# A change to a kernel

A Trainium2 kernel in raw Bass. Each change is traced through the code before it is run; then its result is given, and at the end why.

## The inputs

From the reference program:

~~~python
kernel_name = 'mk_flamingo_gated_d4_seqx_r8_63cf46'
~~~

The reference program's inputs, by name, type and shape:

~~~text
x: float32 [4, 256, 128]
ctx_1024: float32 [4, 1601, 128]
ctxb_2048x8: float32 [4, 1601, 8]
mask_1x1xSxS2_bk1: bool [1, 1, 256, 1601]
g_xattn: float32 [4]
g_ffn: float32 [4]
L0_xattn_Wq: float32 [128, 128]
L0_xattn_bq: float32 [128]
L0_xattn_Wk: float32 [128, 128]
L0_xattn_bk: float32 [128]
L0_xattn_Wv: float32 [128, 128]
L0_xattn_bv: float32 [128]
L0_xattn_Wo: float32 [128, 128]
L0_xattn_bo: float32 [128]
L0_ffn_W_fc: float32 [512, 128]
L0_ffn_ln_w: float32 [512]
L0_ffn_ln_b: float32 [512]
L0_ffn_W_proj: float32 [128, 512]
L1_xattn_q_w: float32 [128, 128]
L1_xattn_q_b: float32 [128]
L1_xattn_k_w: float32 [128, 128]
L1_xattn_k_b: float32 [128]
L1_xattn_v_w: float32 [128, 128]
L1_xattn_v_b: float32 [128]
L1_xattn_kg_w: float32 [128, 128]
L1_xattn_kg_b: float32 [128]
L1_xattn_vg_w: float32 [128, 128]
L1_xattn_vg_b: float32 [128]
L1_xattn_out_w: float32 [128, 128]
L1_xattn_out_b: float32 [128]
L1_xattn_gate: float32 []
L1_ffn_Wr: float32 [128, 8]
L1_ffn_W1: float32 [8, 128, 512]
L1_ffn_b1: float32 [8, 512]
L1_ffn_W2: float32 [8, 512, 128]
L1_ffn_b2: float32 [8, 128]
L2_xattn_wq: float32 [128, 128]
L2_xattn_wk: float32 [128, 128]
L2_xattn_wv: float32 [128, 128]
L2_xattn_wo: float32 [128, 128]
L2_ffn_w_freq_real: float32 [128, 128]
L2_ffn_w_freq_imag: float32 [128, 128]
L2_ffn_bias: float32 [128]
L3_xattn_Wq: float32 [128, 128]
L3_xattn_Wk: float32 [128, 128]
L3_xattn_Wv: float32 [128, 128]
L3_xattn_Wo: float32 [128, 128]
L3_ffn_gate_w: float32 [128, 8]
L3_ffn_gate_b: float32 [8]
L3_ffn_w1: float32 [8, 128, 256]
L3_ffn_b1: float32 [8, 256]
L3_ffn_w2: float32 [8, 256, 128]
L3_ffn_b2: float32 [8, 128]
~~~

## The kernel

This version passes the check below. Parts that the changes do not touch are left out, as marked.

~~~python
from contextlib import ExitStack
import concourse.bass as bass
from concourse import mybir
F32 = mybir.dt.float32
F16 = mybir.dt.float16
U8 = mybir.dt.uint8
ALU = mybir.AluOpType
ACT = mybir.ActivationFunctionType
AX = mybir.AxisListType
P = 128
B, S, D = 4, 256, 128
H, DH = 16, 8
S2 = 1601
TOK = B * S
NT = TOK // P
# ... lines 16 to 18 left out
PAUSE = 2
PAIRS = HG // 2
R = 32
KQ = 3 * DH
KM = KQ + 2
SCALE = 1.0 / DH ** 0.5
LN_EPS = 1e-5
# ... lines 26 to 31 stand in the diff
LKT = S // P
VW = D
E1, HID0, HID1, HID3 = 8, 512, 512, 256
def chunk_cols(nk):
    if nk == S2:
        w = S2 // 4
        return [(0, w + 1, 2), (2 * w + 1, w, 2)]
# ... lines 39 to 71 left out
        return [(k, None if k == self.turn else k - (k > self.turn)) for k in range(self.uses) if not (first and k == self.turn)]
def runs():
    out = []
    for layer, nk, mask in ((0, S2, False), (1, S, False), (1, S2, False), (2, S2, False), (3, S2, True)):
        out.append(Run(len(out), layer, nk, mask, out[-1] if out else None))
    return out
RUNS = runs()
LOCAL = 1
IN_DMAS = 16 * (1 + HG) // 2
FREE_SCORE, FREE_EXP, FREE_PT, FREE_PV = 2, 5, 2, 1
FREE_UP, FREE_HID, FREE_ACC = 4, 3, 8
ROUTE_V = [(3, 12, 0), (15, 24, 12)]
SQUARE = [("L0_xattn_Wq", 0), ("L0_xattn_Wk", 0), ("L0_xattn_Wv", 0), ("L0_xattn_Wo", 0),
          ("L1_xattn_q_w", 1), ("L1_xattn_k_w", 1), ("L1_xattn_v_w", 1), ("L1_xattn_kg_w", 1),
          ("L1_xattn_vg_w", 1), ("L1_xattn_out_w", 1),
          ("L2_xattn_wq", 1), ("L2_xattn_wk", 1), ("L2_xattn_wv", 1), ("L2_xattn_wo", 1),
          ("L3_xattn_Wq", 1), ("L3_xattn_Wk", 1), ("L3_xattn_Wv", 1), ("L3_xattn_Wo", 1)]
SQ = {n: i for i, (n, _) in enumerate(SQUARE)}
TURNED = [i for i, (_, t) in enumerate(SQUARE) if t]
COLS = [("L1_ffn_b1", 32), ("L3_ffn_b1", 16), ("L0_ffn_ln_w", 4), ("L0_ffn_ln_b", 4), ("L0_xattn_bq", 1),
        ("L0_xattn_bk", 1), ("L1_xattn_q_b", 1), ("L1_xattn_k_b", 1), ("L1_xattn_kg_b", 1)]
# ... lines 93 to 110 left out
BK = ["L0_xattn_bk", "L1_xattn_k_b", "L1_xattn_kg_b", None, None]
BV = ["L0_xattn_bv", "L1_xattn_v_b", "L1_xattn_vg_b", None, None]
BO = ["L0_xattn_bo", "L1_xattn_out_b", None, None]
def flamingo(nc, a, out, last=4.0):
    ctx = ExitStack()
    with ctx:
        def sb(name, shape, dt=F32):
            return ctx.enter_context(nc.sbuf_tensor(name, shape, dt))
        def sem(name):
            return ctx.enter_context(nc.semaphore(name))
# ... lines 121 to 124 left out
        xnT = sb("xnT", [P, TOK])
        wsq = sb("wsq", [P, len(SQUARE), D])
        ident = sb("ident", [P, P])
        ident16 = sb("ident16", [P, P], F16)
        mask_eye = sb("mask_eye", [P, P], F16)
# ... lines 130 to 135 left out
        k1c = sb("k1c", [P, 2, S2 + 1], F16)
        k2c = sb("k2c", [P, 2, S2 + 1], F16)
        v_all = sb("v_all", [P, B, KT, VW])
# ... lines 139 to 142 left out
        q1c = sb("q1c", [P, TOK], F16)
        q2c = sb("q2c", [P, TOK], F16)
        kp1 = [sb(f"kp1_{i}", [P, S2 + 1], F16) for i in range(2)]
        kp2 = [sb(f"kp2_{i}", [P, S2 + 1], F16) for i in range(2)]
        qp1 = [sb(f"qp1_{i}", [P, HG, S], F16) for i in range(2)]
        qp2 = [sb(f"qp2_{i}", [P, HG, S], F16) for i in range(2)]
# ... lines 149 to 154 left out
        m16 = [sb(f"m16_{i}", [P, QT, 2, HG], F16) for i in range(2)]
        ms = [sb(f"ms_{i}", [2 * HG, S], F16) for i in range(2)]
        mask01 = sb("mask01", [P, QT, S2], F16)
        mask_add = sb("mask_add", [P, QT, 4, S2 // 4 + 1], F16)
# ... lines 159 to 178 left out
        w_up = [sb(f"w_up_{i}", [P, HID1]) for i in range(2)]
        w_dn = [sb(f"w_dn_{i}", [P, 4, D]) for i in range(2)]
        b1_now = [sb(f"b1_now_{i}", [P, 4]) for i in range(2)]
# ... lines 182 to 184 left out
        lmax = sb("lmax", [P, NT])
        lex = sb("lex", [P, NT, E1])
        lsh = sb("lsh", [P, NT, E1])
        lsum = sb("lsum", [P, NT])
        lrec = sb("lrec", [P, NT])
        prob = sb("prob", [P, NT, E1])
        earlier = sb("earlier", [P, E1, E1])
# ... lines 192 to 197 stand in the diff
        early = early_mem[1][:, :, :, :].rearrange("p a b q -> p (a b q)")
        tern = early[:, 0:2 * HID0].rearrange("p (k d) -> p k d", k=2)
        tern_neg = early[:, 2 * HID0:4 * HID0].rearrange("p (k d) -> p k d", k=2)
        h0 = o_all[:, :, :].rearrange("p u q -> p (u q)").rearrange("p (t n) -> p t n", n=HID0)
        hT = [m[:, :, :, :].rearrange("p a b q -> p (a b q)").rearrange("p (c n) -> p c n", c=4) for m in early_mem]
        one16 = v_loc[:, :, :, :].rearrange("p b k d -> p (b k d)").bitcast(F16)[:, 0:S2]
        masked = [m.bitcast(F16)[:, 0:2 * (S2 // 4 + 1)].rearrange("p (z n) -> p z n", z=2)
                  for m in (wfcT[:, :], wprT[:, :, :].rearrange("p c d -> p (c d)"))]
        ctx_raw = o_all[:, :, :].rearrange("p u q -> p (u q)")[:, 0:2 * KT * D].rearrange(
            "p (b k d) -> p b k d", b=2, d=D)
        mask8 = kp1[1][:, 0:S2].bitcast(U8).rearrange("p (t n) -> p t n", t=QT)
        wfc_raw = kp1[0][:, 0:2 * HID0].bitcast(F32).rearrange("p (c d) -> p c d", d=D)
        wpr_raw = kp2[0][:, 0:2 * HID0].bitcast(F32)
        gate_in = kp2[1][:, 0:2 * B * KT * 8].bitcast(F32).rearrange("p (b k c) -> p b k c", b=B, k=KT)
# ... lines 212 to 217 stand in the diff
        pa = [ctx.enter_context(nc.psum_tensor(f"score_ring_{i}", [P, 2, 512], F32)) for i in range(2)]
        pe_ = [ctx.enter_context(nc.psum_tensor(f"exp_ring_{i}", [P, 512], F32)) for i in range(3)]
        po = ctx.enter_context(nc.psum_tensor("pv_bank", [P, 512], F32))
        PB = [pa[0][:, 0, :], pa[0][:, 1, :], pa[1][:, 0, :], pa[1][:, 1, :],
              pe_[0][:, :], pe_[1][:, :], pe_[2][:, :], po[:, :]]
        ctxT_d = dram("ctxT_d", [B, P, S2], F32)
        k_d = [dram(f"k_d{r.index}", [UNITS, P, r.nk], F16) for r in RUNS]
        q_d = [dram(f"q_d{l}", [UNITS, P, S], F16) for l in range(4)]
        ld_x, ld_w, ld_wt, ld_cols, ld_rows, ld_mask, ld_gate, ld_misc, ld_fc = [
            sem(n) for n in ("ld_x", "ld_w", "ld_wt", "ld_cols", "ld_rows", "ld_mask", "ld_gate", "ld_misc", "ld_fc")]
        consts = sem("consts")
        dconst = sem("dconst")
        padded0, padded = sem("padded0"), sem("padded")
        w_turned, w_kept = sem("w_turned"), sem("w_kept")
        prep_v = sem("prep_v")
        prep_a = sem("prep_a")
        prep_p = sem("prep_p")
        ctx_t, ctx_e = sem("ctx_t"), sem("ctx_e")
        prep_w, prep_p0, f_ve, f_rs, r_acc = [sem(n) for n in ("prep_w", "prep_p0", "f_ve", "f_rs", "r_acc")]
        ctx_in, ctx_out, c_ld, k_out, in1, in2, m_in, e_w = [
            [sem(f"{n}_{i}") for i in range(2)] for n in ("ctx_in", "ctx_out", "c_ld", "k_out", "in1", "in2", "m_in", "e_w")]
        ln_st, ln_mv, ln_ve, ln_rs, ln_xn, ln_t, ln_xt = [
            sem(n) for n in ("ln_st", "ln_mv", "ln_ve", "ln_rs", "ln_xn", "ln_t", "ln_xt")]
        q_ps, q_f, q_1, q_2, q_out, q_out2 = [sem(n) for n in ("q_ps", "q_f", "q_1", "q_2", "q_out", "q_out2")]
        k_ps, v_ps, k_1, k_2, v_ok = [sem(n) for n in ("k_ps", "v_ps", "k_1", "k_2", "v_ok")]
        lk_ps, lk_1, lk_2, lk_out, lv_ok = [sem(n) for n in ("lk_ps", "lk_1", "lk_2", "lk_out", "lv_ok")]
        score, score_free = sem("score"), sem("score_free")
        q_kept = sem("q_kept")
        mx_done, m_ok = sem("mx_done"), sem("m_ok")
        fill, exped = sem("fill"), sem("exped")
        pv, o_ok, vg_ok = sem("pv"), sem("o_ok"), sem("vg_ok")
        o_t, o_rec, o_inv, o_n, o_add, on_t, on_e, y_ps, y_t, x_ok = [
            sem(n) for n in ("o_t", "o_rec", "o_inv", "o_n", "o_add", "on_t", "on_e", "y_ps", "y_t", "x_ok")]
        f_up, f_act, f_st0, f_st, f_n, f_t, f_ht, f_dn, f_x = [
# ... lines 252 to 258 stand in the diff
        row = lambda name, n: spread[:, ROW[name or "zero"]:ROW[name or "zero"] + n]
        over = lambda ap, n: ap.unsqueeze(1).broadcast_to([P, n, ap.shape[-1]])
        parts = [l for l in range(4) if l < last]
        ffns = [l for l in range(4) if l + 0.5 < last]
        done = [r for r in RUNS if r.layer in parts]
        LN_T, LN_X = NT, 2
        def ln_at(layer, ffn):
            return 2 * layer + ffn
# ... lines 267 to 270 left out
        def _(sp):
# ... lines 272 to 300 left out
            for k, name in enumerate(("dft_cos", "dft_sin", "dft_nsin")):
# ... lines 302 to 308 left out
            def split_rows(dst, b, part):
                v = dst[4 * b:4 * b + 4].rearrange("g (i r) n -> (g i) r n", r=R)
                return v[:, DH * part:DH * part + DH, :]
# ... lines 312 to 356 left out
            def k_store(r, g, b):
                n = B * g + b
                sp.wait_ge(k_1, 4 * (n + 1))
                for part in (0, 2):
                    sp.dma_start(split_rows(k_d[r.index], b, part), k1c[:, b % 2, 0:S2]).then_inc(k_out[b % 2], 16)
                sp.wait_ge(k_2, 4 * (n + 1))
                sp.dma_start(split_rows(k_d[r.index], b, 1), k2c[:, b % 2, 0:S2]).then_inc(k_out[b % 2], 16)
            def q_store(l):
                sp.wait_ge(q_2, 2 * (l + 1))
                for b in range(B):
                    for part, src in ((0, q1c), (1, q1c), (2, q2c))[:2 if l else 3]:
                        sp.dma_start(split_rows(q_d[l], b, part), src[:, b * S:b * S + S]).then_inc(q_out, 16)
# ... lines 369 to 381 left out
            def loads(r):
                def maxima(n, par):
                    sp.dma_start(qp2[par][KQ:KQ + 2, :, :], ms[par][:, :]).then_inc(m_in[par], 16)
                def unit(n, par, p1=True, p2=True, first=False):
                    sp.wait_ge(q_kept, r.u0 + n + 1)
                    sp.sem_inc(passed_sp, 1)
# ... lines 388 to 397 left out
                with sp.Fori(0, (UNITS - 4) // 2) as t:
                    unit(2 * t + 1, 1)
                    unit(2 * t + 2, 0)
                unit(UNITS - 3, 1)
                unit(UNITS - 2, 0, p1=False)
                unit(UNITS - 1, 1, p1=False, p2=False)
            def experts(l, which, w_up_d, w_dn_d, hid):
                cc = hid // P
                with sp.Fori(0, E1 // 2) as t:
                    for k in range(2):
                        sp.wait_ge(e_dn, FREE_HID + 2 * E1 * which + 2 * (2 * t + k) - 2)
                        sp.dma_start(w_up[k][:, 0:hid], w_up_d[2 * t + k]).then_inc(e_w[k], 16)
                        sp.dma_start(w_dn[k][:, 0:cc, :],
                                     w_dn_d[2 * t + k].rearrange("(c p) d -> p c d", p=P)).then_inc(e_w[k], 16)
            for l in parts:
                for r in done:
                    if r.layer == l and not r.local:
                        k_prep(r)
                for r in done:
                    if r.layer == l:
                        if not r.local:
# ... lines 419 to 423 left out
                if l in ffns and l == 1:
                    experts(l, 0, a["L1_ffn_W1"], a["L1_ffn_W2"], HID1)
                if l in ffns and l == 3:
                    experts(l, 1, a["L3_ffn_w1"], a["L3_ffn_w2"], HID3)
            sp.wait_ge(x_ok, NT * len(parts) + NT * len(ffns))
            sp.dma_start(out.rearrange("b (t p) d -> p (b t) d", p=P), x[:, :, :]).then_inc(stored, 16)
            sp.wait_ge(stored, 16)
        @block.gpsimd
        def _(pool):
# ... lines 433 to 446 left out
            def weights(which):
                for i, (name, turned) in which:
                    dst = wraw[:, TURNED.index(i), :] if turned else wsq[:, i, :]
                    pool.dma_start(dst, a[name]).then_inc(ld_wt if turned else ld_w, 16)
            weights([w for w in enumerate(SQUARE) if not w[1][1]])
            def norm(s):
                for m in range(2):
                    half = slice(4 * m, 4 * m + 4)
                    pool.wait_ge(ln_mv, NT * s + 4 * m + 4)
                    pool.tensor_scalar(var_eps[:, half], mv[:, half, 1], LN_EPS, None, ALU.add).then_inc(ln_ve, 1)
                    pool.wait_ge(ln_ve, 2 * s + m + 1)
                    pool.tensor_tensor(rstd[:, half], var_eps[:, half], minus_half[:, half], ALU.pow).then_inc(ln_rs, 1)
            def local_store():
                pool.wait_ge(lk_2, 2)
                for b in range(B):
                    rows_ = k_d[LOCAL][4 * b:4 * b + 4].rearrange("g (i r) n -> (g i) r n", r=R)
                    for part, src in ((0, lk1), (2, lk1), (1, lk2)):
                        pool.dma_start(rows_[:, DH * part:DH * part + DH, :], src[:, b * S:b * S + S]
                                       ).then_inc(lk_out, 16)
            def expert_bias(which, hid, bcol):
                cc = hid // P
                biases = cols[:, COL[bcol]:COL[bcol] + E1 * cc].rearrange("p (e c) -> p e c", c=cc)
                with pool.Fori(0, E1 // 2) as t:
# ... lines 470 to 475 stand in the diff
                    pool.wait_ge(lv_ok, NT)
                else:
                    pool.wait_ge(v_ok, 4 * B * (r.ctx + 1))
                def copy(b, g, par):
                    src = v[:, b, :, R * g:R * g + R].rearrange("p k (j d) -> p k j d", d=DH)
                    if r.layer == 0:
                        pool.tensor_tensor(vg[par][:, :, :, 0:DH], src,
                                           gate[:, b, :].unsqueeze(2).unsqueeze(3).broadcast_to([P, KT, HG, DH]),
                                           ALU.mult).then_inc(vg_ok, 1)
# ... lines 485 to 493 left out
                with pool.Fori(1, B) as b:
# ... lines 495 to 497 left out
            for l in parts:
                norm(ln_at(l, 0))
                if l:
                    pool.wait_ge(q_2, 2 * (l + 1))
                    for b in range(B):
                        pool.dma_start(
                            q_d[l][4 * b:4 * b + 4].rearrange("g (i r) n -> (g i) r n", r=R)[:, 2 * DH:3 * DH, :],
                            q2c[:, b * S:b * S + S]).then_inc(q_out2, 16)
                if l == 1:
                    local_store()
                if l == 0:
                    weights([w for w in enumerate(SQUARE) if w[1][1]])
# ... lines 510 to 519 left out
                if l == 1:
                    pool.wait_ge(o_n, NT * 3)
                    pool.tensor_tensor(on[:, :, :], on[:, :, :], on_loc[:, :, :], ALU.add).then_inc(o_add, 1)
                if l in ffns:
                    norm(ln_at(l, 1))
                    if l in (1, 3):
                        expert_bias(l // 2, HID1 if l == 1 else HID3, "L1_ffn_b1" if l == 1 else "L3_ffn_b1")
                    if l == 0:
                        for m in range(2):
                            half = slice(4 * m, 4 * m + 4)
                            pool.wait_ge(f_st, 4 * (m + 1))
                            pool.tensor_scalar(var_eps[:, half], mv[:, half, 1], LN_EPS, None, ALU.add
# ... lines 532 to 536 left out
        def _(act):
            act.sem_inc(exped, FREE_EXP)
            act.sem_inc(o_ok, FREE_PV)
            act.sem_inc(e_act, FREE_UP)
# ... lines 541 to 544 left out
            def spread_vectors():
                act.wait_ge(prep_p, 1)
                act.activation(cols[:, :], PB[0][:, 0:NCOL], ACT.Copy).then_inc(prep_a, 1)
                act.wait_ge(prep_p, 2)
                act.activation(spread[:, 0:512], PB[1], ACT.Copy).then_inc(prep_a, 1)
                act.wait_ge(prep_p, 3)
                act.activation(spread[:, 512:NROW], PB[2][:, 0:NROW - 512], ACT.Copy).then_inc(prep_a, 1)
                act.wait_ge(prep_a, 3)
                act.activation(tg[:, :], spread[:, ROW["g_xattn"]:ROW["g_xattn"] + 8], ACT.Tanh).then_inc(prep_a, 1)
                act.activation(lgate[:, 0:1], row("L1_xattn_gate", 1), ACT.Exp, scale=-1.0).then_inc(prep_a, 1)
            def weights():
                for m in range(0, len(TURNED), 4):
                    k = min(4, len(TURNED) - m)
                    act.wait_ge(w_turned, m // 4 + 1)
                    act.activation(wsq[:, TURNED[m]:TURNED[m] + k, :], PB[m // 4][:, 0:k * D].rearrange(
                        "p (k d) -> p k d", k=k), ACT.Copy).then_inc(w_kept, 1)
                act.wait_ge(prep_v, 1)
                act.activation(gate_e[:, :, :], gate[:, :, :], ACT.Exp, scale=-10.0 / 8, bias=1.0).then_inc(prep_a, 1)
                act.wait_ge(prep_p, 4)
                act.activation(wfcT[:, :], PB[7], ACT.Copy).then_inc(prep_a, 1)
                act.wait_ge(prep_p, 5)
                act.activation(wprT[:, :, :], PB[4].rearrange("p (c d) -> p c d", c=4), ACT.Copy).then_inc(prep_a, 1)
                act.wait_ge(prep_p, 6)
                act.activation(a12[:, :, :], PB[5][:, 0:2 * D].rearrange("p (k d) -> p k d", k=2), ACT.Copy
                               ).then_inc(prep_a, 1)
                act.wait_ge(prep_p, 7)
                act.activation(mfreq[:, :], PB[6][:, 0:D], ACT.Copy, scale=1.0 / D).then_inc(prep_a, 1)
            def ctx_turned(b):
                if b >= 2:
                    act.wait_ge(ctx_out[b % 2], 16 * (b // 2))
                for m in range(4):
                    k = min(4 * P, S2 - m * 4 * P)
                    act.wait_ge(ctx_t, 4 * b + m + 1)
                    act.activation(ctxT[:, b % 2, m * 4 * P:m * 4 * P + k], PB[4 + m][:, 0:k], ACT.Copy
                                   ).then_inc(ctx_e, 1)
            def normT(s):
                for m in range(2):
                    act.wait_ge(ln_t, 2 * s + m + 1)
                    act.activation(xnT[:, m * 512:m * 512 + 512], PB[m], ACT.Copy).then_inc(ln_xt, 1)
            def k_split(r):
                g = r.ctx
                w = S2 // 4
                for b in range(B):
# ... lines 588 to 595 left out
                    for c in range(4):
                        lo = c * w + min(c, 1)
                        act.wait_ge(k_ps, 4 * n + c + 1)
                        act.activation(k1c[:, b % 2, lo:lo + w + (c == 0)], PB[c][:, 0:w + (c == 0)], ACT.Identity,
                                       bias=col(BK[r.index])).then_inc(k_1, 1)
            def q_split(l):
                for m in range(2):
# ... lines 603 to 605 left out
                    act.activation(q1c[:, m * 512:m * 512 + 512], qf[:, m * 512:m * 512 + 512], ACT.Copy
                                   ).then_inc(q_1, 1)
            def local_split():
                for m in range(2):
                    act.wait_ge(lk_ps, m + 1)
                    act.activation(lk1[:, m * 512:m * 512 + 512], PB[2 + m], ACT.Identity,
                                   bias=col(BK[LOCAL])).then_inc(lk_1, 1)
            def attention(r):
                def evac(n):
                    act.wait_ge(pv, FREE_PT + r.step0 + (n + 1) * r.kt)
                    act.activation(o_all[:, n, :], po[:, 0:S], ACT.Copy).then_inc(o_ok, 1)
# ... lines 617 to 630 left out
                with act.Fori(0, UNITS // 2 - 1) as t:
# ... lines 632 to 635 left out
            def post(l):
                for m in range(2):
                    act.wait_ge(on_t, 2 * l + m + 1)
                    act.activation(onT[:, m * 512:m * 512 + 512], PB[4 + m], ACT.Copy).then_inc(on_e, 1)
            def ffn0():
                for T in range(NT):
                    act.wait_ge(f_up, T + 1)
                    act.activation(h0[:, T, :], PB[2 + T % 4], ACT.Gelu).then_inc(f_act, 1)
                for m in range(2):
                    for c in range(4):
                        act.wait_ge(f_t, 4 * m + c + 1)
# ... lines 647 to 652 stand in the diff
                    act.wait_ge(r_ct, 2 * which + m + 1)
                    act.activation(combT[:, m * 512:m * 512 + 512], PB[2 + m][0:E1, :], ACT.Copy).then_inc(r_cc, 1)
            def experts(which, hid, func):
                cc = hid // P
                up0 = which and 2 * E1 * (HID1 // P)
                with act.Fori(0, E1 // 2) as t:
                    for k in range(2):
                        act.wait_ge(e_b, E1 * which + 2 * t + k + 1)
                        for hf in range(2):
# ... lines 662 to 668 stand in the diff
                normT(ln_at(l, 0))
                q_split(l)
                if l == 1:
                    local_split()
                for r in done:
                    if r.layer == l and not r.local:
                        k_split(r)
# ... lines 676 to 679 left out
                if l in ffns:
                    normT(ln_at(l, 1))
                    if l == 0:
                        ffn0()
                    if l == 1:
                        route(0)
                        experts(0, HID1, ACT.Gelu)
                    if l == 3:
                        route(1)
                        experts(1, HID3, ACT.Relu)
        @block.vector
        def _(dve):
# ... lines 692 to 695 left out
            dve.memset(v_all[:, :, FULL, :], 0.0).then_inc(dconst, 1)
            for m in qp1:
                dve.memset(m[:, :, :], 0.0).then_inc(dconst, 1)
            def weights():
                dve.wait_ge(dconst, 5)
                dve.wait_ge(ld_fc, 32)
                dve.tensor_reduce(wabs[:, 0:1], wfc_raw[:, :, :].rearrange("p c d -> p (c d)"), AX.X, ALU.add,
                                  apply_absolute_value=True).then_inc(prep_w, 1)
                dve.tensor_reduce(wabs[:, 1:2], wpr_raw[:, :], AX.X, ALU.add, apply_absolute_value=True).then_inc(prep_w, 1)
                dve.wait_ge(prep_p0, 1)
                half = 0.5 / (HID0 * D)
                dve.tensor_scalar(whalf[:, 0, :], PB[7][:, 0:2], half, 0.5e-6, ALU.mult, ALU.add).then_inc(prep_w, 1)
                dve.wait_ge(prep_w, 3)
                dve.tensor_scalar(whalf[:, 1, :], whalf[:, 0, :], -1.0, None, ALU.mult).then_inc(prep_w, 1)
                dve.wait_ge(prep_w, 4)
                for k, src in enumerate((wfc_raw[:, :, :].rearrange("p c d -> p (c d)"), wpr_raw[:, :])):
# ... lines 712 to 714 left out
                for k in range(2):
                    dve.tensor_tensor(tern[:, k, :], tern[:, k, :], tern_neg[:, k, :], ALU.subtract).then_inc(prep_w, 1)
                dve.wait_ge(ld_gate, 32 * B)
                dve.tensor_reduce(gate[:, :, :], gate_in[:, :, :, :], AX.X, ALU.add, apply_absolute_value=True
                                  ).then_inc(prep_v, 1)
                dve.wait_ge(prep_a, 6)
                dve.tensor_scalar(gate_e[:, :, :], gate_e[:, :, :], 1.0, None, ALU.add).then_inc(prep_v, 1)
                dve.wait_ge(prep_v, 2)
                dve.reciprocal(gate[:, :, :], gate_e[:, :, :]).then_inc(prep_v, 1)
                dve.tensor_scalar(lgate[:, 1:2], lgate[:, 0:1], 1.0, None, ALU.add).then_inc(prep_v, 1)
# ... lines 725 to 727 left out
                dve.tensor_scalar(lgate[:, 2:3], lgate[:, 0:1], -1.0, 1.0, ALU.mult, ALU.add).then_inc(prep_v, 1)
                dve.wait_ge(ld_mask, 16)
                dve.tensor_copy(mask01[:, :, :], mask8[:, :, :]).then_inc(prep_v, 1)
                for c, (lo, w, nb) in enumerate(chunk_cols(S2)):
                    for z in range(nb):
                        at = lo + z * (S2 // 4)
                        dve.tensor_scalar(mask_add[:, :, 2 * c + z, 0:w], mask8[:, :, at:at + w], -BIG, None, ALU.mult
                                          ).then_inc(prep_v, 1)
                dve.wait_ge(prep_v, 11)
            dve.sem_inc(score_free, FREE_SCORE)
            dve.sem_inc(e_acc, FREE_ACC)
            dve.wait_ge(ld_x, 16)
            def statistics(s, m):
                if s:
                    dve.wait_ge(x_ok, NT * (s - 1) + 4 * m + 4)
                for T in range(4 * m, 4 * m + 4):
                    dve.bn_stats(stats[:, T, :], x[:, T, :]).then_inc(ln_st, 1)
                for T in range(4 * m, 4 * m + 4):
                    dve.wait_ge(ln_st, NT * s + T + 1)
                    dve.bn_aggr(mv[:, T, :], stats[:, T, :]).then_inc(ln_mv, 1)
            def norm(s):
                for T in range(NT):
                    if T % 4 == 0:
                        dve.wait_ge(ln_rs, 2 * s + T // 4 + 1)
                    dve.tensor_scalar(xn[:, T, :], x[:, T, :], mv[:, T, 0:1], rstd[:, T:T + 1],
                                      ALU.subtract, ALU.mult).then_inc(ln_xn, 1)
            def k_split(r):
                g = r.ctx
                w = S2 // 4
                for b in range(B):
# ... lines 758 to 762 left out
                    for c in range(4):
# ... lines 764 to 766 left out
                        dve.scalar_tensor_tensor(out=k2c[:, b % 2, lo:hi], in0=PB[c][:, 0:hi - lo],
                                                 scalar=col(BK[r.index]), in1=k1c[:, b % 2, lo:hi],
                                                 op0=ALU.add, op1=ALU.subtract).then_inc(k_2, 1)
                    for c in range(4):
# ... lines 771 to 773 left out
                        dve.tensor_tensor(v_all[0:pr, b, 4 * c:4 * c + k, :],
                                          PB[4 + c][0:pr, 0:k * VW].rearrange("p (k d) -> p k d", k=k),
                                          row(BV[r.index], D)[0:pr].unsqueeze(1).broadcast_to([pr, k, D]),
                                          ALU.add).then_inc(v_ok, 1)
            def q_split(l):
                if l:
                    dve.wait_ge(q_2, 2 * l)
                for m in range(2):
                    sl = slice(m * 512, m * 512 + 512)
                    dve.wait_ge(q_ps, 2 * l + m + 1)
                    dve.tensor_scalar(qf[:, sl], PB[2 + m], col(BQ[l]), SCALE, ALU.add, ALU.mult).then_inc(q_f, 1)
                for m in range(2):
                    sl = slice(m * 512, m * 512 + 512)
                    dve.wait_ge(q_1, 2 * l + m + 1)
                    dve.tensor_tensor(q2c[:, sl], qf[:, sl], q1c[:, sl], ALU.subtract).then_inc(q_2, 1)
            def local_split():
                dve.wait_ge(padded, 16 * B * (len(RUNS) - 1))
                for m in range(2):
                    sl = slice(m * 512, m * 512 + 512)
                    dve.wait_ge(lk_1, m + 1)
                    dve.scalar_tensor_tensor(out=lk2[:, sl], in0=PB[2 + m], scalar=col(BK[LOCAL]),
                                             in1=lk1[:, sl], op0=ALU.add, op1=ALU.subtract).then_inc(lk_2, 1)
                for m in range(2):
                    dve.wait_ge(lk_ps, 3 + m)
                    dve.tensor_tensor(v_loc[:, 2 * m:2 * m + 2, :, :],
                                      PB[4 + m].rearrange("p (b k d) -> p b k d", b=2, k=2),
                                      row(BV[LOCAL], D).unsqueeze(1).unsqueeze(1).broadcast_to([P, 2, 2, D]),
                                      ALU.add).then_inc(lv_ok, 4)
            def attention(r):
                cpt = len(r.chunks)
                def piece(n, par, k, j, first):
# ... lines 805 to 809 left out
                    if r.mask:
                        dve.wait_ge(score_free, r.use(n, k, first) + (k != r.turn + 1))
                        dve.sem_inc(passed, 1)
                        dve.tensor_tensor_reduce(
                            out=masked[j % 2][:, :, 0:w], in0=src,
                            in1=mask_add[:, qt, 2 * c:2 * c + 2, 0:w],
                            scale=1.0, scalar=-3.0e38, op0=ALU.add, op1=ALU.max,
# ... lines 817 to 819 left out
                def split_maxima(n, par, first):
# ... lines 821 to 829 left out
                    dve.tensor_tensor(m16[par][:, :, 1, :], nmc[par][:, :, :], m16[par][:, :, 0, :],
                                      ALU.subtract).then_inc(m_ok, 1)
                def keep_rows(par, slot, use):
                    dve.wait_ge(score, use + 1)
                    dve.tensor_copy(ms[par][:, :], pa[slot][:, 0, :].bitcast(F16)[0:2 * HG, 0:S]
# ... lines 835 to 846 left out
                with dve.Fori(0, UNITS // 2 - 1) as t:
# ... lines 848 to 851 left out
            def heads_out(r):
                dst = on_loc if r.local else on
                bank = lambda T: PB[T % 4].rearrange("p (h c) -> p h c", c=R)
                for m in range(0, NT, 4):
# ... lines 856 to 862 left out
                    for T in range(m, m + 4):
                        dve.scalar_tensor_tensor(
                            out=dst[:, T, :].rearrange("p (h d) -> p h d", d=DH), in0=bank(T)[:, :, 0:DH], scalar=coef,
                            in1=rec[:, T, :].unsqueeze(2).broadcast_to([P, H, DH]), op0=ALU.mult, op1=ALU.mult
                            ).then_inc(o_n, 1)
            def residual(s, bank_of, bias, gate_col, ready, at, then):
                for m in range(2):
                    dve.wait_ge(ready, at + m + 1)
                    dve.tensor_tensor(ytmp[:, 4 * m:4 * m + 4, :], PB[bank_of + m].rearrange("p (k d) -> p k d", k=4),
                                      row(bias, D).unsqueeze(1).broadcast_to([P, 4, D]), ALU.add).then_inc(y_t, 1)
                    dve.wait_ge(y_t, 2 * s + m + 1)
                    dve.scalar_tensor_tensor(out=x[:, 4 * m:4 * m + 4, :], in0=ytmp[:, 4 * m:4 * m + 4, :],
                                             scalar=tg[:, gate_col:gate_col + 1], in1=x[:, 4 * m:4 * m + 4, :],
                                             op0=ALU.mult, op1=ALU.add).then_inc(x_ok, 4)
# ... lines 877 to 887 left out
                    scale_h(T)
            def scale_h(T):
                dve.wait_ge(f_rs, T // 4 + 1)
                dve.tensor_scalar(h0[:, T, :], h0[:, T, :], mv[:, T, 0:1], rstd[:, T:T + 1],
                                  ALU.subtract, ALU.mult).then_inc(f_n, 1)
            def route(which):
                cnt = [ROUTE_V[which][2]]
# ... lines 895 to 900 stand in the diff
                                        ).unsqueeze(1).broadcast_to([P, NT, E1]), ALU.add))
                dve.wait_ge(r_v, cnt[0])
                step(dve.tensor_reduce(lmax[:, :], lg[:, :, :], AX.X, ALU.max))
                dve.wait_ge(r_v, cnt[0])
                step(dve.tensor_tensor(lsh[:, :, :], lg[:, :, :], lmax[:, :].unsqueeze(2).broadcast_to([P, NT, E1]),
                                       ALU.subtract))
                assert cnt[0] == ROUTE_V[which][0]
                dve.wait_ge(r_a, which + 1)
                if which:
                    step(dve.tensor_reduce(lsum[:, :], lex[:, :, :], AX.X, ALU.add))
                    dve.wait_ge(r_v, cnt[0])
                    step(dve.reciprocal(lrec[:, :], lsum[:, :]))
                    dve.wait_ge(r_v, cnt[0])
                    step(dve.tensor_tensor(prob[:, :, :], lex[:, :, :],
                                           lrec[:, :].unsqueeze(2).broadcast_to([P, NT, E1]), ALU.mult))
                    dve.wait_ge(r_v, cnt[0])
                key = prob if which else lg
                val = prob if which else lex
# ... lines 919 to 922 left out
                dve.wait_ge(r_v, cnt[0])
                step(dve.tensor_tensor(tied[:, :, :, :], tied[:, :, :, :],
                                       earlier[:, :, :].unsqueeze(1).broadcast_to([P, NT, E1, E1]), ALU.mult))
                dve.wait_ge(r_v, cnt[0])
                step(dve.tensor_tensor(above[:, :, :, :], above[:, :, :, :], tied[:, :, :, :], ALU.add))
                dve.wait_ge(r_v, cnt[0])
                step(dve.tensor_reduce(rank[:, :, :], above[:, :, :, :], AX.X, ALU.add))
                dve.wait_ge(r_v, cnt[0])
                step(dve.scalar_tensor_tensor(out=(comb if which else chosen)[:, :, :], in0=rank[:, :, :], scalar=1.5,
                                              in1=val[:, :, :], op0=ALU.is_lt, op1=ALU.mult))
                dve.wait_ge(r_v, cnt[0])
                if not which:
                    step(dve.tensor_reduce(lsum[:, :], chosen[:, :, :], AX.X, ALU.add))
                    dve.wait_ge(r_v, cnt[0])
                    step(dve.reciprocal(lrec[:, :], lsum[:, :]))
                    dve.wait_ge(r_v, cnt[0])
# ... lines 939 to 962 stand in the diff
                    dve.scalar_tensor_tensor(out=x[:, 4 * m:4 * m + 4, :], in0=acc[:, 4 * m:4 * m + 4, :],
                                             scalar=tg[:, gate_col:gate_col + 1], in1=x[:, 4 * m:4 * m + 4, :],
                                             op0=ALU.mult, op1=ALU.add).then_inc(x_ok, 4)
                    if then is not None:
                        statistics(then, m)
            for m in range(2):
                statistics(0, m)
            n_res = 0
            for l in parts:
                norm(ln_at(l, 0))
# ... lines 973 to 982 left out
                residual(n_res, 6, BO[l], l, y_ps, 2 * l, ln_at(l, 1) if l in ffns else None)
                n_res += 1
                if l in ffns:
                    after = ln_at(l + 1, 0) if l + 1 in parts else None
                    norm(ln_at(l, 1))
                    if l == 0:
                        ffn0()
                        residual(n_res, 6, None, 4, f_dn, 0, after)
                        n_res += 1
                    if l == 2:
                        residual(n_res, 6, "L2_ffn_bias", 6, f_dn, 2, after)
# ... lines 994 to 1000 stand in the diff
            pe.wait_ge(consts, 12)
            pe.sem_inc(pv, FREE_PT)
            pe.sem_inc(e_dn, FREE_HID)
            def ctx_turn(b):
                pe.wait_ge(ctx_in[b % 2], 32 * (b // 2 + 1))
                for m in range(4):
# ... lines 1007 to 1087 left out
            def queries(l):
                for m in range(2):
                    pe.wait_ge(ln_xt, 2 * ln_at(l, 0) + m + 1)
                    pe.matmul(PB[2 + m], sq(WQ[l]), xnT[:, m * 512:m * 512 + 512], start=True, stop=True
                              ).then_inc(q_ps, 1)
            def local_kv():
                pe.wait_ge(q_f, 4)
                for m in range(2):
                    pe.matmul(PB[2 + m], sq(WK[LOCAL]), xnT[:, m * 512:m * 512 + 512], start=True, stop=True
                              ).then_inc(lk_ps, 1)
                for m in range(2):
                    for T in range(4 * m, 4 * m + 4):
                        ins = pe.matmul(PB[4 + m][:, (T % 4) * VW:(T % 4) * VW + VW], xnT[:, T * P:T * P + P],
# ... lines 1101 to 1104 left out
            def attention(r):
                cpt = len(r.chunks)
                def turn(par, slot, use):
                    pe.wait_ge(score_free, use + FREE_SCORE - 1)
                    for qt in range(QT):
                        ins = pe.transpose(pa[slot][:, 0, :].bitcast(F16)[0:2 * HG, qt * P:qt * P + P],
# ... lines 1111 to 1188 left out
                with pe.Fori(0, UNITS // 2 - 2) as t:
# ... lines 1190 to 1221 left out
            def ffn0():
                for T in range(NT):
                    if T % 4 == 0:
                        pe.wait_ge(ln_xt, 2 * ln_at(0, 1) + T // 4 + 1)
                    if T >= 4:
                        pe.wait_ge(f_act, T - 3)
                    pe.matmul(PB[2 + T % 4], xnT[:, T * P:T * P + P], wfcT[:, :], start=True, stop=True
# ... lines 1229 to 1239 left out
                for m in range(2):
                    for k in range(4):
                        for c in range(4):
                            pe.wait_ge(f_ht, 4 * m + c + 1)
                            ins = pe.matmul(PB[6 + m][:, k * D:k * D + D], hT[m][:, c, k * P:k * P + P],
                                            wprT[:, c, :], start=(c == 0), stop=(c == 3))
                    ins.then_inc(f_dn, 1)
            def ffn2():
                for T in range(NT):
                    if T % 4 == 0:
                        pe.wait_ge(ln_xt, 2 * ln_at(2, 1) + T // 4 + 1)
                    ins = pe.matmul(PB[6 + T // 4][:, (T % 4) * D:(T % 4) * D + D], xnT[:, T * P:T * P + P],
# ... lines 1252 to 1254 left out
            def route(which, l):
                for T in range(NT):
                    if T % 4 == 0:
                        pe.wait_ge(ln_xt, 2 * ln_at(l, 1) + T // 4 + 1)
                    ins = pe.matmul(PB[2][:, T * E1:T * E1 + E1], xnT[:, T * P:T * P + P], wr[:, which, :],
                                    start=True, stop=True)
                ins.then_inc(r_ps, 1)
                pe.wait_ge(r_v, ROUTE_V[which][1])
                for T in range(NT):
                    ins = pe.transpose(PB[2 + T // 4][0:E1, (T % 4) * P:(T % 4) * P + P], comb[:, T, :], ident[:, :])
                    if T % 4 == 3:
                        ins.then_inc(r_ct, 1)
                for T in range(NT):
                    if T % 4 == 0:
                        pe.wait_ge(r_cc, 2 * which + T // 4 + 1)
                    ins = pe.matmul(PB[6 + T // 4][:, (T % 4) * D:(T % 4) * D + D], combT[:, T * P:T * P + P],
                                    b2[:, which, :], start=True, stop=True)
                    if T % 4 == 3:
                        ins.then_inc(r_b, 1)
# ... lines 1274 to 1296 stand in the diff
            for l in parts:
                normT(ln_at(l, 0))
                queries(l)
                if l == 1:
                    local_kv()
                for r in done:
                    if r.layer == l and not r.local:
                        kv(r)
# ... lines 1305 to 1310 left out
                if l in ffns:
                    normT(ln_at(l, 1))
# ... lines 1313 to 1316 left out
                    if l in (1, 3):
                        route(l // 2, l)
                        experts(l // 2, HID1 if l == 1 else HID3)
# ... lines 1320 to 1342 left out
~~~

## The check

Each version is built for the chip and then run in the instruction-level simulator with its race detector on. The run must end, and the outputs must be finite and agree with the reference within bounds. A version can fail by a data race, a semaphore race, a deadlock, NaN or inf, wrong values, a read of memory that it has not written, or a refusal by the build. The simulator fills memory that was never written with NaN and refuses most reads of bytes that still belong to an earlier tile. The race detector takes semaphore waits and drains, with what follows from them, as order. Queue order serves between TensorE's matmuls and transposes, except in the row-tile case below; on another engine it does not order a compute instruction's write after an earlier compute instruction's read, whatever the distance. It also counts as data races, when nothing orders them, two engines on one PSUM bank and 32-partition quadrant, reads included; two matmuls from different row tiles of one tiling mode into one bank and quadrant; and two Pool instructions in which different Q7 cores both read or both write the same 16 partitions, the cores being counted from each operand's start partition. A wait on an engine's compute instruction covers its earlier compute instructions. Most reads of SBUF or PSUM bytes last written under another tensor's name are refused, padding included.

## Change 1, to the kernel above

~~~diff
--- before.py
+++ after.py
@@ -26,6 +26,8 @@
 BIG = 60000.0
 MIN_MAX = -30000.0
 TINY = 1e-30
+PRODUCTS = ((1, 0), (0, 0), (0, 1))
+WSCALE = 256.0
 FULL = S2 // P
 TAIL = S2 - FULL * P
 KT = FULL + 1
@@ -192,6 +194,7 @@
         rank = sb("rank", [P, NT, E1])
         chosen = sb("chosen", [P, NT, E1])
         comb = sb("comb", [P, NT, E1])
+        comb_s = sb("comb_s", [P, NT, E1])
         combT = sb("combT", [E1, TOK])
         early = early_mem[0][:, :, :, :].rearrange("p a b q -> p (a b q)")
         wraw = early[:, 0:len(TURNED) * D].rearrange("p (k d) -> p k d", d=D)
@@ -212,6 +215,13 @@
         above, tied = [k2c[:, i, 0:2 * NT * E1 * E1].bitcast(F32).rearrange("p (t e j) -> p t e j", t=NT, e=E1)
                        for i in range(2)]
         lk1, lk2 = [xn[:, 4 * i:4 * i + 4, :].rearrange("p t d -> p (t d)").bitcast(F16) for i in range(2)]
+        free16 = v_all[:, :, :, :].rearrange("p b k d -> p (b k d)").bitcast(F16)
+        hs = [[free16[:, (2 * i + part) * 4 * 512:(2 * i + part + 1) * 4 * 512].rearrange("p (c n) -> p c n", c=4)
+               for part in range(2)] for i in range(2)]
+        ws = [[[free16[:, (16 + 4 * i + 2 * k + part) * 512:(17 + 4 * i + 2 * k + part) * 512] for part in range(2)]
+               for k in range(2)] for i in range(2)]
+        wus, wds = ws
+        xs = [q1c, q2c]
         onT = qf
         acc = on
         ytmp = on_loc
@@ -252,7 +262,8 @@
             sem(n) for n in ("f_up", "f_act", "f_st0", "f_st", "f_n", "f_t", "f_ht", "f_dn", "f_x")]
         r_ps, r_v, r_a, r_ct, r_cc, r_b = [sem(n) for n in ("r_ps", "r_v", "r_a", "r_ct", "r_cc", "r_b")]
         e_up, e_act, e_dn, e_acc, e_b = [sem(n) for n in ("e_up", "e_act", "e_dn", "e_acc", "e_b")]
-        stored, passed, passed_sp = sem("stored"), sem("passed"), sem("passed_sp")
+        x_1, x_2, e_w1, e_w2, e_h2 = [sem(n) for n in ("x_1", "x_2", "e_w1", "e_w2", "e_h2")]
+        stored, passed, passed_sp, passed_p = [sem(n) for n in ("stored", "passed", "passed_sp", "passed_p")]
         block = ctx.enter_context(nc.Block())
         sq = lambda name: wsq[:, SQ[name], :]
         col = lambda name, k=0: cols[:, (COL[name] if name else ZCOL) + k:(COL[name] if name else ZCOL) + k + 1]
@@ -470,6 +481,12 @@
                     for k in range(2):
                         pool.wait_ge(e_dn, FREE_HID + 2 * E1 * which + 2 * (2 * t + k) - 2)
                         pool.tensor_copy(b1_now[k][:, 0:cc], biases[:, 2 * t + k, :]).then_inc(e_b, 1)
+                        pool.wait_ge(e_w[k], 16 * (E1 * which + 2 * t + 2))
+                        pool.sem_inc(passed_p, 1)
+                        pool.tensor_scalar(wus[k][0][:, 0:hid], w_up[k][:, 0:hid], WSCALE, None, ALU.mult
+                                           ).then_inc(e_w1, 1)
+                        pool.tensor_scalar(wds[k][0][:, 0:hid], w_dn[k][:, 0:cc, :].rearrange("p c d -> p (c d)"),
+                                           WSCALE, None, ALU.mult).then_inc(e_w1, 1)
             def unit_v(r):
                 v = v_loc if r.local else v_all
                 if r.local:
@@ -647,6 +664,10 @@
                         act.activation(hT[m][:, c, :], PB[c], ACT.Identity, scale=col("L0_ffn_ln_w", c),
                                        bias=col("L0_ffn_ln_b", c)).then_inc(f_ht, 1)
             def route(which):
+                for m in range(2):
+                    sl = slice(m * 512, m * 512 + 512)
+                    act.wait_ge(ln_xt, 2 * ln_at(2 * which + 1, 1) + m + 1)
+                    act.activation(xs[0][:, sl], xnT[:, sl], ACT.Copy).then_inc(x_1, 1)
                 act.wait_ge(r_v, ROUTE_V[which][0])
                 act.activation(lex[:, :, :], lsh[:, :, :], ACT.Exp).then_inc(r_a, 1)
                 for m in range(2):
@@ -662,7 +683,10 @@
                             act.wait_ge(e_dn, FREE_HID + 2 * E1 * which + 2 * (2 * t + k) + hf - 1)
                             for c in range(cc):
                                 act.wait_ge(e_up, up0 + (2 * t + k) * 2 * cc + hf * cc + c + 1)
-                                act.activation(hT[hf][:, c, :], PB[(hf * cc + c) % 4], func, bias=b1_now[k][:, c:c + 1]).then_inc(e_act, 1)
+                                act.activation(hT[hf][:, c, :], PB[(hf * cc + c) % 4], func,
+                                               bias=b1_now[k][:, c:c + 1], scale=1.0 / WSCALE)
+                                act.activation(hs[hf][0][:, c, :], PB[(hf * cc + c) % 4], func,
+                                               bias=b1_now[k][:, c:c + 1], scale=1.0 / WSCALE).then_inc(e_act, 1)
             ctx_turned(0)
             spread_vectors()
             for l in parts:
@@ -895,6 +919,10 @@
                 def step(ins, n=1):
                     ins.then_inc(r_v, 1)
                     cnt[0] += 1
+                for m in range(2):
+                    sl = slice(m * 512, m * 512 + 512)
+                    dve.wait_ge(x_1, 2 * which + m + 1)
+                    dve.tensor_tensor(xs[1][:, sl], xnT[:, sl], xs[0][:, sl], ALU.subtract).then_inc(x_2, 1)
                 dve.wait_ge(r_ps, which + 1)
                 step(dve.tensor_tensor(lg[:, :, :], PB[2][:, 0:NT * E1].rearrange("p (t e) -> p t e", e=E1),
                                        (row("L3_ffn_gate_b", E1) if which else row("zero", E1)
@@ -939,24 +967,46 @@
                     step(dve.tensor_tensor(comb[:, :, :], chosen[:, :, :],
                                            lrec[:, :].unsqueeze(2).broadcast_to([P, NT, E1]), ALU.mult))
                 assert cnt[0] == ROUTE_V[which][1], cnt
+                dve.tensor_scalar(comb_s[:, :, :], comb[:, :, :], 1.0 / WSCALE, None, ALU.mult).then_inc(r_acc, 1)
                 for m in range(2):
                     dve.wait_ge(r_b, 2 * which + m + 1)
                     dve.tensor_copy(acc[:, 4 * m:4 * m + 4, :], PB[6 + m].rearrange("p (k d) -> p k d", k=4)
                                     ).then_inc(r_acc, 1)
-            def experts(which):
-                dve.wait_ge(r_acc, 2 * which + 2)
-                by_expert = comb[:, :, :].rearrange("p t e -> p e t")
-                with dve.Fori(0, E1 // 2) as t:
-                    for k in range(2):
-                        for hf in range(2):
-                            q = 2 * E1 * which + 2 * (2 * t + k) + hf
-                            dve.wait_ge(e_dn, FREE_HID + q + 1)
-                            dve.wait_ge(e_acc, 4 * q + 4)
-                            for T in range(4):
-                                dve.scalar_tensor_tensor(
-                                    out=acc[:, 4 * hf + T, :], in0=PB[4 + hf][:, T * D:T * D + D],
-                                    scalar=by_expert[:, 2 * t + k, 4 * hf + T:4 * hf + T + 1], in1=acc[:, 4 * hf + T, :],
-                                    op0=ALU.mult, op1=ALU.add).then_inc(e_acc, 1)
+            def experts(which, hid):
+                cc = hid // P
+                act0 = which and 2 * E1 * (HID1 // P)
+                dve.wait_ge(r_acc, 3 * which + 3)
+                by_expert = comb_s[:, :, :].rearrange("p t e -> p e t")
+                def second_parts(e, k):
+                    for i, (w, parts_) in enumerate(((w_up[k][:, 0:hid], wus[k]),
+                                                     (w_dn[k][:, 0:cc, :].rearrange("p c d -> p (c d)"), wds[k]))):
+                        dve.wait_ge(e_w1, 2 * (E1 * which + e) + i + 1)
+                        dve.scalar_tensor_tensor(out=parts_[1][:, 0:hid], in0=w, scalar=WSCALE,
+                                                 in1=parts_[0][:, 0:hid], op0=ALU.mult, op1=ALU.subtract
+                                                 ).then_inc(e_w2, 1)
+                def expert(e, k, more=True):
+                    for hf in range(2):
+                        for c in range(cc):
+                            dve.wait_ge(e_act, FREE_UP + act0 + e * 2 * cc + hf * cc + c + 1)
+                            dve.tensor_tensor(hs[hf][1][:, c, :], hT[hf][:, c, :], hs[hf][0][:, c, :], ALU.subtract
+                                              ).then_inc(e_h2, 1)
+                    if more:
+                        second_parts(e + 1, 1 - k)
+                    for hf in range(2):
+                        q = 2 * E1 * which + 2 * e + hf
+                        dve.wait_ge(e_dn, FREE_HID + q + 1)
+                        dve.wait_ge(e_acc, 4 * q + 4)
+                        for T in range(4):
+                            dve.scalar_tensor_tensor(
+                                out=acc[:, 4 * hf + T, :], in0=PB[4 + hf][:, T * D:T * D + D],
+                                scalar=by_expert[:, e, 4 * hf + T:4 * hf + T + 1], in1=acc[:, 4 * hf + T, :],
+                                op0=ALU.mult, op1=ALU.add).then_inc(e_acc, 1)
+                second_parts(0, 0)
+                with dve.Fori(0, E1 // 2 - 1) as t:
+                    expert(2 * t, 0)
+                    expert(2 * t + 1, 1)
+                expert(E1 - 2, 0)
+                expert(E1 - 1, 1, more=False)
             def experts_out(which, s, gate_col, then):
                 dve.wait_ge(e_acc, 8 + 4 * 2 * E1 * (which + 1))
                 for m in range(2):
@@ -994,7 +1044,7 @@
                         n_res += 1
                     if l in (1, 3):
                         route(l // 2)
-                        experts(l // 2)
+                        experts(l // 2, HID1 if l == 1 else HID3)
                         experts_out(l // 2, n_res, 4 + l, after)
         @block.tensor
         def _(pe):
@@ -1274,23 +1324,28 @@
             def experts(which, hid):
                 cc = hid // P
                 act0 = which and 2 * E1 * (HID1 // P)
+                pe.wait_ge(x_2, 2 * which + 2)
                 with pe.Fori(0, E1 // 2) as t:
                     for k in range(2):
                         e = 2 * t + k
-                        pe.wait_ge(e_w[k], 16 * (E1 * which + 2 * t + 2))
+                        pe.wait_ge(e_w2, 2 * (E1 * which + e) + 2)
                         for hf in range(2):
                             for c in range(cc):
                                 pe.wait_ge(e_act, FREE_UP + act0 + e * 2 * cc + hf * cc + c - 3)
-                                pe.matmul(PB[(hf * cc + c) % 4], w_up[k][:, c * P:c * P + P],
-                                          xnT[:, hf * 512:hf * 512 + 512], start=True, stop=True).then_inc(e_up, 1)
+                                for i, (wp, xp) in enumerate(PRODUCTS):
+                                    ins = pe.matmul(PB[(hf * cc + c) % 4], wus[k][wp][:, c * P:c * P + P],
+                                                    xs[xp][:, hf * 512:hf * 512 + 512], start=(i == 0), stop=(i == 2))
+                                ins.then_inc(e_up, 1)
                         for hf in range(2):
                             q = 2 * E1 * which + 2 * e + hf
                             pe.wait_ge(e_acc, 4 * q + 4)
-                            pe.wait_ge(e_act, FREE_UP + act0 + e * 2 * cc + (hf + 1) * cc)
+                            pe.wait_ge(e_h2, act0 + e * 2 * cc + (hf + 1) * cc)
                             for T in range(4):
                                 for c in range(cc):
-                                    ins = pe.matmul(PB[4 + hf][:, T * D:T * D + D], hT[hf][:, c, T * P:T * P + P],
-                                                    w_dn[k][:, c, :], start=(c == 0), stop=(c == cc - 1))
+                                    for i, (wp, hp) in enumerate(PRODUCTS):
+                                        ins = pe.matmul(PB[4 + hf][:, T * D:T * D + D], hs[hf][hp][:, c, T * P:T * P + P],
+                                                        wds[k][wp][:, c * D:c * D + D], start=(c == 0 and i == 0),
+                                                        stop=(c == cc - 1 and i == 2))
                             ins.then_inc(e_dn, 1)
             ctx_turn(0)
             spread_vectors()
~~~

### Trace

1. The hunks in order.
- Constants `PRODUCTS` and `WSCALE = 256.0`.
- New SBUF tensor `comb_s`, the shape of `comb`.
- Views on `v_all` as fp16: `hs`, `wus`, `wds`. `xs` names `q1c`, `q2c`.
- Semaphores `x_1, x_2, e_w1, e_w2, e_h2, passed_p`.
- Pool `expert_bias`: waits `e_w[k]`, writes the first weight parts, increments `e_w1`.
- ACT `route`: copies `xnT` into `xs[0]`, increments `x_1`.
- ACT `experts`: two activations per chunk, into `hT` and `hs[hf][0]`; only the second increments `e_act`.
- DVE `route`: writes `xs[1]`; `comb_s` is computed from `comb` with a third `r_acc` increment.
- DVE `experts`: second weight parts (`e_w2`), second hidden parts (`e_h2`), accumulation scaled by `comb_s`.
- The DVE call takes `hid`.
- PE `experts`: three fp16 products per term, waits on `x_2`, `e_w2`, `e_h2`.

2. Sizes of the views. `v_all` holds 4 * 13 * 128 = 6656 fp32, or 13312 fp16 per partition. `hs` ends at (2+1+1) * 2048 = 8192. `ws` starts at 16 * 512 = 8192 and ends at (17+4+2+1) * 512 = 12288. Everything fits, nothing overlaps, and the views keep the tensor's own name. `comb_s` adds 8 * 8 * 4 = 256 bytes per partition, a small growth.

3. Can Pool overwrite a weight half that PE still reads? For expert e, Pool waits `e_dn` >= 3 + 2e - 2 = 2e + 1 (which = 0). PE starts from 3 and adds 2 per expert, so expert e-2 is finished at 3 + 2(e-1) = 2e + 1. At e = 0 and 1 the thresholds 1 and 3 are met by FREE_HID; at e = 4 it is 9, which is experts 0 to 2; at e = 7 it is 15, experts 0 to 5. DVE's reads of that half come before `e_w2`, which PE awaits. SP's reload of `w_up[k]` uses the same threshold, so it follows both readers. The slot is safe.

4. Weight arrival. Pool waits `e_w[k]` >= 16(8 which + 2t + 2). Two DMAs of 16 per use make 32(t+1) in the first phase: 32, 64, 96, 128 match; the second phase starts at 128 + 32 = 160 against 16 * 10. The next pair of DMAs is held by `e_dn`, which depends on this wait through `e_w1`, `e_w2` and PE, so no foreign increment can fill the count.

5. Hidden halves. ACT waits `e_dn` >= 3 + 2e + hf - 1, which is PE's down product for (e-1, hf). PE had waited `e_h2` for it, so DVE's reads of `hT[hf]` and `hs[hf][0]` are covered too. DVE writes `hs[hf][1]` after `e_act`, which descends from the same wait. The uncounted activation into `hT` precedes the counted one, and a wait on an engine's compute instruction covers its earlier compute instructions. `e_h2` thresholds: e * 2cc + (hf+1)cc gives 4, 8 for e = 0 and 60, 64 for e = 7; with cc = 2 and act0 = 64 they run from 66 to 96. These agree with one increment per chunk.

6. Circular waiting? `second_parts(e + 1)` needs `e_w1` for e+1, and Pool needs `e_dn` 2e + 3, which is expert e-1 complete. DVE is then inside expert e, whose weights were released earlier, and PE's up products for e do not need e+1. The prologue covers expert 0, the loop covers 0 to 5 with three trips, and the tail covers 6 and 7 with `more=False`. `e_w2` reaches 16 per phase as PE expects. No cycle appears.

7. `xs` in `q1c`, `q2c`. ACT waits `ln_xt` of the FFN norm, which comes after attention has consumed the stored queries. DVE waits `x_1`. PE waits `x_2` 2 which + 2. fp16 operands on TensorE into fp32 PSUM are legal, and `start` is on the first product only, per bank column range, with each T group closed before the next begins.

8. `r_acc` counts. The old wait was 2 which + 2; three increments now give 3 and 6, matching `3 * which + 3`. DVE's reads of `comb_s` in `experts` are therefore ordered.

9. The read of `comb` by the new instruction. For which = 0 the printed order on DVE is:
`step(dve.tensor_tensor(comb[:, :, :], chosen[:, :, :], ...lrec...))`, then `assert cnt[0] == ROUTE_V[which][1], cnt`, then `dve.tensor_scalar(comb_s[:, :, :], comb[:, :, :], 1.0 / WSCALE, ...)`.
Is there a wait between them? `step` increments `r_v` to 12, and every earlier dependent pair in `route` has `dve.wait_ge(r_v, cnt[0])` in between. The last such wait stands before the write of `comb`, at 11. The assert runs in Python and emits nothing. PE waits for `r_v` 12, but DVE waits on nothing derived from it until `r_b`, which follows the new instruction. So DVE reads `comb` directly behind its own write with no semaphore. The Trainium skill's VectorE page says that the DRAIN does not make a same-engine read-after-write safe, and that stale trailing columns were measured without a semaphore. The checker takes waits and drains as order, so this pair is an unordered write and read of all 64 columns of `comb`.

10. The other phase. For which = 1, `comb` is written by the `is_lt` step, and `dve.wait_ge(r_v, cnt[0])` follows before `if not which`. There the read is ordered. The fault is in phase 0 only, on the layer 1 FFN, and it lies on every schedule.

11. A later doubt: `dve.memset(v_all[:, :, FULL, :], 0.0)` runs once, and tail writes cover only `[0:pr]` rows. After layer 1, `hs` has overwritten chunk 12 of batch 0 (fp16 columns 3072 to 3327) on all 128 partitions, and layers 2 and 3 do not show a new clearing. Pool's printed `src = v[:, b, :, ...]` takes all partitions. Whether the PV product uses rows 65 to 127 is in left-out lines, so this could give wrong values later but stays open.

12. Is v_all free when reused at layer 1? Pool waited `o_n` NT * 3, which follows all PV products, and those follow its `vg` copies. Layer 2's rewrite of `v_all` by DVE follows its own wait on the last `e_dn`. Both close.

13. Weighing. The slot, count and capacity questions close. The missing wait of step 9 is certain on every schedule and is met in the first routing phase, before the stale pad rows of step 11 could matter. The forecast is a data race reported on `comb` between the normalising `tensor_tensor` and the `comb_s` scaling, both on DVE.

Verdict before the run: it fails with a data race (chance of passing: 6 in 100).

### Result

The version failed with a data race.

~~~text
RaceCondition: Single-core race (core 0)
READ(comb) without proper synchronization with prior op WRITE(comb) which is DVE instruction #1232, but this READ is only synchronized with DVE instructions through #1231.
Prior Instruction I-5435 : DVE TensorTensor wait:S[r_v]>=11 out=[dt.float32@comb_set:[[64, 128], [1, 64]]] in=[dt.float32@chosen_set:[[64, 128], [1, 64]], dt.float32@lrec_set:[[8, 128], [1, 8], [0, 8]]] op=AluOpType.mult  update:S[r_v]++1
Current Instruction I-5436 : DVE TensorScalarPtr out=[dt.float32@comb_s_set:[[64, 128], [1, 64]]] in=[dt.float32@comb_set:[[64, 128], [1, 64]], 0.00390625] op0=AluOpType.mult reverse0=False op1=AluOpType.bypass reverse1=False apply_transpose=False is_tensor_scalar_addr=False is_scalar_tensor_tensor=False is_tensor_tensor_scan=False negate_second_output=False  update:S[r_acc]++1
~~~

## Trying a fix

Step 9 found it: I-5435 is the `comb` write, waiting on `r_v` 11; I-5436 is the unguarded `comb_s` scaling. The repair supplies `r_v` 12. Step 11's overwritten zeros in `v_all` are also restored before layer 2, since whether they are used is open.

~~~diff
--- before.py
+++ after.py
@@ -968,4 +968,5 @@
                                            lrec[:, :].unsqueeze(2).broadcast_to([P, NT, E1]), ALU.mult))
                 assert cnt[0] == ROUTE_V[which][1], cnt
+                dve.wait_ge(r_v, cnt[0])
                 dve.tensor_scalar(comb_s[:, :, :], comb[:, :, :], 1.0 / WSCALE, None, ALU.mult).then_inc(r_acc, 1)
                 for m in range(2):
@@ -1010,4 +1011,6 @@
             def experts_out(which, s, gate_col, then):
                 dve.wait_ge(e_acc, 8 + 4 * 2 * E1 * (which + 1))
+                if not which:
+                    dve.memset(v_all[:, :, FULL, :], 0.0)
                 for m in range(2):
                     dve.scalar_tensor_tensor(out=x[:, 4 * m:4 * m + 4, :], in0=acc[:, 4 * m:4 * m + 4, :],
~~~

Waiting for `r_v` 12 orders `comb` before its reader and moves no count; phase 1 repeats a wait already met. The memset follows the last `e_dn`, so PE has finished with `hs` and `ws`; the `x_ok` wait in `statistics` covers it before layer 2 writes `v_all`. No space is added. The remaining risk is an ordering that rests on left-out lines or a fault hidden behind the first race. Chance of passing: 80 in 100.

The patched version passed the check.

The run confirms that the wait on `r_v` 12 cures the reported race; the patched version was not run on a chip. The wait gives up only what DVE could start before `comb` is complete. The `memset` of chunk 12 of `v_all` was not tested alone, and its need is a guess at left-out lines: the pass proves neither that the zeros are read nor that they are not.

## Why change 1 failed

The deciding rule is that queue order on DVE does not order a read after a write. It comes from the message and from the VectorE page, which reports stale reads on trn2 between consecutive ops. A chip is therefore exposed to stale weights in `comb_s`; this exact pair was not run on one.

Before the change, DVE next read `comb` in `experts`, after `r_b`, which PE raises only behind its own wait on `r_v` 12.

The trace in hindsight. Step 9 decided it. Step 6 is wrong in one detail: only expert 7 is called with `more=False`, while `expert(E1 - 2, 0)` keeps the default and prepares the second parts of expert 7. The recounts hold: `r_acc` 3 and 6, the `e_dn` thresholds, and the view ends 8192 and 12288.

Step 11 is incomplete: besides batch 0, chunk 12 of batch 1 (fp16 columns 6400 to 6655) lies in `hs` and that of batch 2 (9728 to 9983) in `wus[1][1]`. The `memset` in the patched version clears that chunk in all four batches before layer 2, so the doubt no longer matters there; whether the stale rows would have changed a value stays open.

Step 7's claim that the stored queries are consumed, and step 9's "every earlier dependent pair", rest partly on left-out lines.

To carry over. When an instruction is inserted on VectorE directly behind the write of its input, look between the two for a semaphore wait that covers the write, or a drain, in each branch that can make that write; waits on the same count by another engine protect only what comes after them.
